# Two adaLN transformer layers with causal attention and routed expert feed-forward blocks

A Trainium2 kernel in raw Bass, and a series of changes to it. Each change is traced through the code, then its result is given.

The kernel runs two layers over 2048 tokens held in SBUF as 16 tiles of 128 rows. Each layer does layer norm, projection, causal attention in head groups of four, an output projection, a second norm, routing, expert products and a weighted gather back into `m.x`. Each stage is an `nc.Block` with one instruction stream per engine, and semaphores carry the order between the streams. Layer 0 walks its eight experts in blocks of 512 rows in `experts0`. Layer 1 walks tiles of 128 rows in `experts1`, with four `rows` and four `eo` slots, two slots of `hT`, `sg`, `hid` and `hidT`, paired PSUM banks `G`, `U`, `X` and `O`, and hardware loops on four queues.

## The inputs

The reference program's inputs, by name, type and shape:

~~~text
L0_attn_x: float32 [1, 2048, 128]
L0_attn_W_q: float32 [128, 128]
L0_attn_W_dkv: float32 [128, 32]
L0_attn_W_uk: float32 [32, 128]
L0_attn_W_uv: float32 [32, 128]
L0_attn_W_o: float32 [128, 128]
L0_attn_ln_gamma: float32 [32]
L0_attn_ln_beta: float32 [32]
L0_ffn_Wr: float32 [8, 128]
L0_ffn_W1: float32 [8, 128, 512]
L0_ffn_W2: float32 [8, 512, 128]
L0_c: float32 [1, 128]
L0_wmod: float32 [128, 768]
L1_attn_Wq: float32 [16, 8, 8]
L1_attn_Wk: float32 [16, 8, 8]
L1_attn_Wv: float32 [16, 8, 8]
L1_attn_Wo: float32 [128, 128]
L1_ffn_gate_w: float32 [8, 128]
L1_ffn_expert_gate: float32 [8, 352, 128]
L1_ffn_expert_up: float32 [8, 352, 128]
L1_ffn_expert_down: float32 [8, 128, 352]
L1_ffn_shared_gate: float32 [352, 128]
L1_ffn_shared_up: float32 [352, 128]
L1_ffn_shared_down: float32 [128, 352]
L1_c: float32 [1, 128]
L1_wmod: float32 [128, 768]
~~~

## The kernel

This version passes the check below. Parts that the changes do not touch are left out, as marked.

~~~python
import numpy as np
import concourse.bass as bass
from concourse import mybir
from concourse.alu_op_type import AluOpType as ALU
from contextlib import ExitStack
F32 = mybir.dt.float32
BF = mybir.dt.bfloat16
U32 = mybir.dt.uint32
I32 = mybir.dt.int32
ACT = mybir.ActivationFunctionType
AX = mybir.AxisListType
P = 128
T = 2048
D = 128
H, HD = 16, 8
TILES = T // P
CH = 512
NC4 = T // CH
TPC = CH // P
LAT = 32
E8 = 8
FF0, FF1 = 512, 352
EPS = 1e-5
NEG = -1e30
SCALE = float(1 / np.sqrt(np.float32(HD)))
GH = 4
NG = H // GH
SHIFT0 = 96
MXBUF = 3
# ... lines 30 to 33 left out
UNITS = [(g, Q if g % 2 == 0 else NC4 - 1 - Q) for g in range(NG) for Q in range(NC4)]
STEPS = [(g, Q, kb) for g, Q in UNITS for kb in range(TPC * (Q + 1))]
NU, NST = len(UNITS), len(STEPS)
UNIT = [UNITS.index(s[:2]) for s in STEPS]
FIRST = [UNIT.index(u) for u in range(NU)] + [NST]
LAST = [max(s for s, x in enumerate(STEPS) if x[0] == g) for g in range(NG)]
TURN_LAG = 3
def max_tiles(g, Q):
    return [(g, Q, j, qb, c) for qb in range(TPC) for j in range(GH) for c in range(Q + 1)]
def max_width(m):
    return CH if m[4] < m[1] else (m[3] + 1) * P
# ... lines 45 to 118 left out
ORDER, ROT = schedule()
NROT = len(ROT)
NORM_AT = {x: k for k, (kind, x) in enumerate(ROT) if kind == "norm"}
class Count:
    def __init__(self, sem):
        self.sem, self.value = sem, 0
# ... lines 125 to 127 left out
def setup(nc, m, w, dram):
    with ExitStack() as ctx:
        sb = lambda n, s, d=F32: ctx.enter_context(nc.sbuf_tensor(n, s, d))
# ... lines 131 to 147 left out
            def _(sp):
                for dst, src in small:
                    sp.dma_start(dst, src).then_inc(loads, 16)
                sp.wait_ge(memset_done, 4)
                for p in range(2):
                    for j in range(GH):
                        sp.dma_start(m.KS[p][SHIFT0:SHIFT0 + 2 * GH, j, :], dram["zo"][j]).then_inc(loads, 16)
                sp.wait_ge(memset_done, 5)
                sp.dma_start(dram["perm1"].rearrange("(b p) d -> p b d", p=P)[:, 0:20], m.xn[:, 0:1].to_broadcast([P, 20, D])).then_inc(loads, 16)
                sp.dma_start(dram["perm1"].rearrange("(b p) d -> p b d", p=P)[:, 20:40], m.xn[:, 0:1].to_broadcast([P, 20, D])).then_inc(loads, 16)
                sp.wait_ge(loads, 16 * (len(small) + 10))
            @block.scalar
            def _(act):
                act.wait_ge(loads, 16 * (len(small) + 10))
                act.activation(scol[:], ccol[:], ACT.Silu).then_inc(silu_done, 1)
            @block.tensor
            def _(pe):
                pe.wait_ge(bc_done, 2)
                for l in range(2):
                    for i, part in enumerate((0, 1, 3, 4)):
                        mm = pe.matmul(m.bank[0][:, 4 * l + i:4 * l + i + 1], wmod[l][:, part * D:(part + 1) * D],
                                       scol[:, l:l + 1], start=True, stop=True)
                mm.then_inc(cols_ready, 1)
                for l in range(2):
                    for i, part in enumerate((2, 5)):
                        mm = pe.matmul(m.bank[1][:, (2 * l + i) * D:(2 * l + i + 1) * D], sbc[:, l, :],
                                       wmod[l][:, part * D:(part + 1) * D], start=True, stop=True)
                mm.then_inc(rows_ready, 1)
# ... lines 176 to 229 left out
def layer_norm(nc, m, n):
    with ExitStack() as ctx:
        sb = lambda name, s, d=F32: ctx.enter_context(nc.sbuf_tensor(f"{name}_ln{n}", s, d))
# ... lines 233 to 238 left out
            def _(v):
                for b in range(TILES):
                    v.bn_stats(st[:, b], m.x[:, b]).then_inc(chain.sem, 1)
                v.wait_ge(chain.sem, chain.next(TILES))
                for b in range(TILES):
                    v.bn_aggr(mv[:, b], st[:, b]).then_inc(chain.sem, 1)
                v.wait_ge(chain.sem, chain.next(TILES))
                v.tensor_scalar(a[:], mv[:, :, 1], EPS, None, ALU.add).then_inc(var_ready, 1)
                v.wait_ge(var_ready, n + 1)
                reciprocal_root(v, (root_done, n + 1), chain, a[:], root[:], y[:], t[:])
                v.sem_inc(rstd_ready, 1)
                for b in range(0, TILES, 2):
                    v.tensor_scalar(m.xn[:, b], m.x[:, b], mv[:, b, 0:1], y[:, b:b + 1], ALU.subtract, ALU.mult).then_inc(xn_done, 1)
            @block.scalar
            def _(act):
                act.wait_ge(var_ready, n + 1)
                act.activation(root[:], a[:], ACT.Sqrt).then_inc(root_done, 1)
            @block.gpsimd
            def _(g):
                g.wait_ge(rstd_ready, n + 1)
                for b in range(1, TILES, 2):
                    g.tensor_scalar(m.xn[:, b], m.x[:, b], mv[:, b, 0:1], y[:, b:b + 1], ALU.subtract, ALU.mult).then_inc(xn_done, 1)
def project(nc, m, L, dram):
    with ExitStack() as ctx:
        sb = lambda name, s, d=F32: ctx.enter_context(nc.sbuf_tensor(f"{name}_pj{L}", s, d))
# ... lines 264 to 277 left out
        PA = (bank[5], bank[7])
        PB = (bank[6], bank[0])
# ... lines 280 to 282 left out
        with nc.Block() as block:
            @block.sync
            def _(sp):
                if L == 0:
                    for dst, key in ((cosT, "cos"), (sinT, "sin")):
                        for g in range(2 * H):
                            sp.dma_start(dst[4 * g:4 * g + 4, :], dram[key]).then_inc(tables, 16)
                for i, key in enumerate(("q_parts", "k_parts")):
                    sp.wait_ge(lo_done, s8 + NC4 * (i + 1))
                    for a3 in range(3):
                        dst = bass.AP(dram[f"{key}{L}"].tensor, a3 * HD * T, [[3 * HD * T, H], [T, HD], [1, T]])
                        sp.dma_start(dst, parts[i][a3][:]).then_inc(stored, 16)
                sp.wait_ge(stored, 96 * (L + 1))
            @block.tensor
            def _(pe):
                for c in range(NC4):
                    for t4 in range(TPC):
                        mm = pe.transpose(bank[c][:, t4 * P:(t4 + 1) * P], m.xn[:, c * TPC + t4], ident)
                    mm.then_inc(turned, 1)
                for c in range(NC4):
                    pe.wait_ge(ht_ready, s4 + c + 1)
                    if L == 0:
                        for b in range(c * TPC, (c + 1) * TPC):
                            mm = pe.matmul(bank[4][:, b * LAT:(b + 1) * LAT], hT[:, b * P:(b + 1) * P], m.wdkv[:], start=True, stop=True)
                        mm.then_inc(lat_ready, 1)
                def heads(s):
# ... lines 309 to 312 left out
                    if L == 0:
                        pe.matmul(PB[s % 2][:], (m.wqr, m.wukr)[i][:], rhs, start=True, stop=True)
                    mm = pe.matmul(PA[s % 2][:], ((m.wq, m.wuk)[i][:] if L == 0 else m.w1bd[:, i]), rhs, start=True, stop=True)
                    mm.then_inc(proj_ready, 1)
                for s in range(NC4):
# ... lines 318 to 324 left out
                for c in range(NC4):
                    if L == 0:
                        pe.wait_ge(latT_ready, c + 1)
                    for t4 in range(TPC):
                        b = c * TPC + t4
                        mm = pe.matmul(bank[1 + c][:, t4 * P:(t4 + 1) * P], (latT if L == 0 else hT)[:, b * P:(b + 1) * P],
                                       m.wuv[:] if L == 0 else m.w1bd[:, 2], start=True, stop=True)
                    mm.then_inc(v_ready, 1)
                for s in range(NC4, 2 * NC4):
                    heads(s)
            @block.scalar
            def _(act):
                for c in range(NC4):
                    act.wait_ge(turned, s4 + c + 1)
                    act.activation(hT[:, c * CH:(c + 1) * CH], bank[c][:], ACT.Identity, bias=m.modc[:, 4 * L:4 * L + 1],
                                   scale=m.modc[:, 4 * L + 1:4 * L + 2]).then_inc(ht_ready, 1)
# ... lines 341 to 408 left out
            def _(g):
                def low(s):
                    i, c = divmod(s, NC4)
                    g.wait_ge(mid_done, s8 + s + 1)
                    g.tensor_tensor(parts[i][2][:, c * CH:(c + 1) * CH], res[s % 2][:], parts[i][1][:, c * CH:(c + 1) * CH],
                                    ALU.subtract).then_inc(lo_done, 1)
                for s in range(2 * NC4):
                    i, c = divmod(s, NC4)
                    g.wait_ge(hi_done, s8 + s + 1)
                    if s >= 2:
                        g.wait_ge(lo_done, s8 + s - 1)
                    g.tensor_tensor(res[s % 2][:], qf[s % 2][:], parts[i][0][:, c * CH:(c + 1) * CH], ALU.subtract).then_inc(r_done, 1)
                    if s:
                        low(s - 1)
                low(2 * NC4 - 1)
def attention(nc, m, L, dram, weight_loads):
    with ExitStack() as ctx:
        sb = lambda name, s, d=F32: ctx.enter_context(nc.sbuf_tensor(f"{name}_at{L}", s, d))
        QS, KS = m.QS, m.KS
        VS = [sb(f"vs{p}", [P, TILES, GH, 32]) for p in range(2)]
# ... lines 429 to 447 left out
        RB, SB, UB = L * NROT, L * NST, L * NU
        GB = L * NG // 2
        with nc.Block() as block:
            @block.sync
            def _(sp):
# ... lines 453 to 461 left out
                load_group(1)
                for dst, src in weight_loads:
                    sp.dma_start(dst, src).then_inc(weights_in, 16)
                for item in ORDER:
# ... lines 466 to 476 left out
            def _(g):
                for p in range(2):
                    g.memset(VS[p][:], 0.).then_inc(vs_filled, 1)
                g.wait_ge(vs_filled, 4 * L + 2)
                for p in range(2):
                    g.memset(VS[p][:, :, :, HD:HD + 1], 1.).then_inc(vs_filled, 1)
                g.wait_ge(vs_filled, 4 * L + 4)
                for gg in range(NG):
                    p, i = gg % 2, gg // 2
                    if i:
                        g.wait_ge(av_done, 2 + SB + LAST[gg - 2] + 1)
                    g.memset(QS[p][SHIFT0:SHIFT0 + 32], 0.).then_inc(rows_zeroed[p], 1)
                    g.wait_ge(rows_zeroed[p], GB + i + 1)
                    g.tensor_copy(VS[p][:, :, :, 0:HD], m.vall[:, :, gg * GH * HD:(gg + 1) * GH * HD].rearrange(
                        "p b (h d) -> p b h d", d=HD)).then_inc(v_copied[p], 1)
                    g.wait_ge(v_copied[p], GB + i + 1)
            @block.tensor
            def _(pe):
# ... lines 495 to 497 left out
                def rotate(k):
# ... lines 499 to 501 left out
                    if kind == "max":
# ... lines 503 to 507 left out
                        pe.matmul(buf[:, 0:w], QS[p][:, j, (4 * Q + qb) * P:(4 * Q + qb + 1) * P],
                                  KS[p][:, j, c * CH:c * CH + w], start=True, stop=True).then_inc(mx_ready, 1)
                    elif kind == "turn":
                        pe.wait_ge(shift_split, UB + x + 1)
# ... lines 512 to 519 left out
                def scores(s, half):
# ... lines 521 to 524 left out
                    for y in range(2):
                        j = 2 * half + y
                        mm = pe.matmul(st[half][:, y, off:CH], KS[p][:, j, kb * P:(kb + 1) * P], QS[p][:, j, Q * CH + off:(Q + 1) * CH],
                                       start=True, stop=True, skip_group_check=diag)
                        if diag:
                            mm = pe.matmul(st[half][:, y, off:off + P], m.identb[:], m.maskTb[:], start=False, stop=True, skip_group_check=True)
                    mm.then_inc(st_ready[half], 1)
                def values(s):
# ... lines 533 to 540 left out
                    for j in range(GH):
                        mm = pe.matmul(avb[32 * j:32 * j + 32, off:CH], VS[p][:, kb, j, :], probs[:, s % 2, j, off:CH],
                                       start=kb == 0, stop=kb == TPC * Q + 3, tile_position=(0, 32 * j), skip_group_check=True)
                    mm.then_inc(av_done, 1)
                for item in ORDER:
# ... lines 546 to 573 left out
            def _(v):
                if L == 0:
                    v.sem_inc(mx_free, MXBUF)
                for k, (kind, x) in enumerate(ROT):
                    buf = mxb[k % MXBUF]
                    v.wait_ge(mx_ready, RB + k + 1)
                    if kind == "max":
# ... lines 581 to 589 left out
                        if (j, qb, c) == (GH - 1, TPC - 1, Q):
                            v.wait_ge(mx_free, RB + k + 1 + MXBUF)
                            v.tensor_reduce(mx[:, u % 4, :], mxp[:, u % 4, :, 0:Q + 1], AX.X, ALU.max, negate=True).then_inc(max_final, 1)
                            v.wait_ge(max_final, UB + u + 1)
                            ns = nsh[:, u % 4].rearrange("p q (j s) -> p (q j) s", s=2)
# ... lines 595 to 607 left out
def output_projection(nc, m, L):
    with ExitStack() as ctx:
        sb = lambda name, s, d=F32: ctx.enter_context(nc.sbuf_tensor(f"{name}_op{L}", s, d))
        rec = sb("rec", [P, TILES, H])
        att, attT = sb("att", [P, TILES, D]), sb("attT", [P, T])
        inv_done, att_ready, turned, attT_ready, o_ready, x_done = (m.sem("op_" + n) for n in "inv att turned attT o x".split())
        s4 = L * NC4
        with nc.Block() as block:
            @block.vector
            def _(v):
                v.reciprocal(rec[:], m.araw[:, :, :, HD]).then_inc(inv_done, 1)
                v.wait_ge(inv_done, L + 1)
                for c in range(NC4):
                    for b in range(c * TPC, (c + 1) * TPC):
                        v.tensor_tensor(att[:, b].rearrange("p (h d) -> p h d", d=HD), m.araw[:, b, :, 0:HD],
                                        rec[:, b].unsqueeze(2).to_broadcast([P, H, HD]), ALU.mult).then_inc(att_ready, 1)
                for c in range(NC4):
                    v.wait_ge(o_ready, s4 + c + 1)
                    xs = m.x[:, c * TPC:(c + 1) * TPC].rearrange("p b d -> p (b d)")
                    v.tensor_tensor(xs, xs, m.bank[4 + c][:], ALU.add).then_inc(x_done, 1)
            @block.tensor
            def _(pe):
                for c in range(NC4):
                    pe.wait_ge(att_ready, TPC * (s4 + c + 1))
                    for t4 in range(TPC):
                        mm = pe.transpose(m.bank[c][:, t4 * P:(t4 + 1) * P], att[:, c * TPC + t4], m.consts[:, C_ID:C_ID + P])
                    mm.then_inc(turned, 1)
                for c in range(NC4):
                    pe.wait_ge(attT_ready, s4 + c + 1)
                    for t4 in range(TPC):
                        b = c * TPC + t4
                        mm = pe.matmul(m.bank[4 + c][:, t4 * P:(t4 + 1) * P], attT[:, b * P:(b + 1) * P], m.wo[L][:], start=True, stop=True)
                    mm.then_inc(o_ready, 1)
            @block.scalar
            def _(act):
                for c in range(NC4):
                    act.wait_ge(turned, s4 + c + 1)
                    act.copy(attT[:, c * CH:(c + 1) * CH], m.bank[c][:]).then_inc(attT_ready, 1)
def route(nc, m, L, dram):
    with ExitStack() as ctx:
        sb = lambda name, s, d=F32: ctx.enter_context(nc.sbuf_tensor(f"{name}_rt{L}", s, d))
# ... lines 649 to 656 left out
        grid = sb("grid", [P, 40, E8])
        turned, ht_ready, logits_ready, counted = (m.sem("rt_" + n) for n in "turned ht logits counted".split())
        both_ready, exp_in, exp_out, pos_ready, scattered = (m.sem("rt_" + n) for n in "both exp_in exp_out pos scattered".split())
        k = m.rt_chain
        s4 = L * NC4
        C = m.consts
        iota = C[:, C_I8:C_I8 + E8].unsqueeze(1).to_broadcast(S3)
        bc = lambda a: a.unsqueeze(2).to_broadcast(S3)
        f2 = lambda a: a.rearrange("p b e -> p (b e)")
        with nc.Block() as block:
            @block.tensor
            def _(pe):
                for c in range(NC4):
                    for t4 in range(TPC):
                        mm = pe.transpose(m.bank[c][:, t4 * P:(t4 + 1) * P], m.xn[:, c * TPC + t4], C[:, C_ID:C_ID + P])
                    mm.then_inc(turned, 1)
                for c in range(NC4):
                    pe.wait_ge(ht_ready, s4 + c + 1)
                    for b in range(c * TPC, (c + 1) * TPC):
                        mm = pe.matmul(m.bank[4][:, b * E8:(b + 1) * E8], hT[:, b * P:(b + 1) * P], m.wr[L][:], start=True, stop=True)
                mm.then_inc(logits_ready, 1)
                pe.wait_ge(both_ready, 2 * L + 2)
                pe.matmul(m.bank[5][:, 0:P], C[:, C_UP:C_UP + P], f2(both[:]), start=True, stop=True)
                pe.matmul(m.bank[6][:, 0:P], ones[:], f2(both[:]), start=True, stop=True).then_inc(counted, 1)
            @block.scalar
            def _(act):
                for c in range(NC4):
                    act.wait_ge(turned, s4 + c + 1)
                    act.activation(hT[:, c * CH:(c + 1) * CH], m.bank[c][:], ACT.Identity, bias=m.modc[:, 4 * L + 2:4 * L + 3],
                                   scale=m.modc[:, 4 * L + 3:4 * L + 4]).then_inc(ht_ready, 1)
                act.wait_ge(exp_in, L + 1)
                if L == 0:
                    act.activation(ex[:], dif[:], ACT.Exp).then_inc(exp_out, 1)
                else:
                    act.activation(f2(val[:]), f2(val[:]), ACT.Exp).then_inc(exp_out, 1)
# ... lines 692 to 785 left out
            def _(g):
                for i in range(2):
                    g.wait_ge(pos_ready, 2 * L + i + 1)
                    for b in range(TILES):
                        g.indirect_dma_start(out=dram[f"perm{L}"], out_offset=bass.IndirectOffsetOnAxis(ap=m.pos[:, i, b:b + 1], axis=0),
                                             in_=m.xn[:, b], in_offset=None).then_inc(scattered, 16)
                g.wait_ge(scattered, (L + 1) * 32 * 16)
def experts0(nc, m, dram, w1, w2):
    with ExitStack() as ctx:
        sb = lambda name, s, d=F32: ctx.enter_context(nc.sbuf_tensor(f"{name}_f0", s, d))
# ... lines 796 to 799 left out
        loaded, stored = [m.sem(f"f0_loaded{i}") for i in range(3)], [m.sem(f"f0_stored{i}") for i in range(2)]
        turned, ht_ready, up_ready, hid_ready, down_ready, eo_ready = (m.sem("f0_" + n) for n in "turned ht up hid down eo".split())
        FB = FF0 // P
        bank = m.bank
        view = lambda t, e: t.rearrange("(b p) d -> p b d", p=P)[:, e * TPC:(e + 1) * TPC]
        with nc.Block() as block:
            @block.sync
            def _(sp):
                for e in range(E8 + 2):
                    if e < E8:
                        if e >= 3:
                            sp.wait_ge(turned, e - 2)
                        sp.dma_start(rows[e % 3][:], view(dram["perm0"], e)).then_inc(loaded[e % 3], 16)
                    if e >= 2:
                        sp.wait_ge(eo_ready, e - 1)
                        sp.dma_start(view(dram["eo0"], e - 2), eo[e % 2][:]).then_inc(stored[e % 2], 16)
                for i in range(2):
                    sp.wait_ge(stored[i], 16 * E8 // 2)
            @block.tensor
            def _(pe):
                def turn(e):
                    pe.wait_ge(loaded[e % 3], 16 * (e // 3 + 1))
                    for t4 in range(TPC):
                        mm = pe.transpose(bank[e % 2][:, t4 * P:(t4 + 1) * P], rows[e % 3][:, t4], m.consts[:, C_ID:C_ID + P])
                    mm.then_inc(turned, 1)
                turn(0)
                for e in range(E8):
                    pe.wait_ge(ht_ready, e + 1)
                    for f in range(FB):
                        if e:
                            pe.wait_ge(hid_ready, (e - 1) * FB + f + 1)
                        pe.matmul(bank[2 + f][:], w1[:, e, f * P:(f + 1) * P], hT[e % 2][:], start=True, stop=True).then_inc(up_ready, 1)
                    if e + 1 < E8:
                        turn(e + 1)
                    if e >= 2:
                        pe.wait_ge(eo_ready, e - 1)
                    for t4 in range(TPC):
                        for f in range(FB):
                            if t4 == 0:
                                pe.wait_ge(hid_ready, e * FB + f + 1)
                            mm = pe.matmul(bank[6 + e % 2][:, t4 * P:(t4 + 1) * P], hid[e % 2][:, f, t4 * P:(t4 + 1) * P], w2[:, e * FB + f],
                                           start=f == 0, stop=f == FB - 1)
                    mm.then_inc(down_ready, 1)
            @block.scalar
            def _(act):
                def modulate(e):
                    act.wait_ge(turned, e + 1)
                    act.activation(hT[e % 2][:], bank[e % 2][:], ACT.Identity, bias=m.modc[:, 2:3], scale=m.modc[:, 3:4]).then_inc(ht_ready, 1)
                modulate(0)
                for e in range(E8):
                    for f in range(FB):
                        if e >= 2 and f == 0:
                            act.wait_ge(down_ready, e - 1)
                        act.wait_ge(up_ready, e * FB + f + 1)
                        act.activation(hid[e % 2][:, f], bank[2 + f][:], ACT.Gelu).then_inc(hid_ready, 1)
                    if e + 1 < E8:
                        modulate(e + 1)
            @block.vector
            def _(v):
                for e in range(E8):
                    if e >= 2:
                        v.wait_ge(stored[e % 2], 16 * (e // 2))
                    v.wait_ge(down_ready, e + 1)
                    v.tensor_tensor(eo[e % 2][:], bank[6 + e % 2][:].rearrange("p (b d) -> p b d", d=D),
                                    m.gates[:, 1:2, :].to_broadcast([P, TPC, D]), ALU.mult).then_inc(eo_ready, 1)
BLOCKS1 = [(0, P), (P, P), (2 * P, FF1 - 2 * P)]
def shared_expert(nc, m, gw, uw, dw):
    with ExitStack() as ctx:
        sb = lambda name, s, d=F32: ctx.enter_context(nc.sbuf_tensor(f"{name}_sh", s, d))
        sg = [sb(f"sg{i}", [P, CH]) for i in range(2)]
        hid = [sb(f"hid{i}", [P, 3, CH]) for i in range(2)]
        tmp = [sb(f"tmp{i}", [P, TPC, D]) for i in range(2)]
        gu_ready, silu_done, hid_ready, down_ready, tmp_ready, x_done = (m.sem("sh_" + n) for n in "gu silu hid down tmp x".split())
        bank, S = m.bank, E8
        with nc.Block() as block:
            @block.tensor
            def _(pe):
                def down(c):
                    if c >= 2:
                        pe.wait_ge(tmp_ready, c - 1)
                    pe.wait_ge(hid_ready, 3 * c + 3)
                    for t4 in range(TPC):
                        for f, (o, w) in enumerate(BLOCKS1):
                            mm = pe.matmul(bank[4 + c % 2][:, t4 * P:(t4 + 1) * P], hid[c % 2][0:w, f, t4 * P:(t4 + 1) * P],
                                           dw[0:w, S, f], start=f == 0, stop=f == 2)
                    mm.then_inc(down_ready, 1)
                for c in range(NC4):
                    for f, (o, w) in enumerate(BLOCKS1):
                        n = 3 * c + f
                        if n >= 2:
                            pe.wait_ge(hid_ready, n - 1)
                        for z, wt in enumerate((gw, uw)):
                            mm = pe.matmul(bank[2 * (n % 2) + z][0:w], wt[:, S, o:o + w], m.hT[:, c * CH:(c + 1) * CH], start=True, stop=True)
                        mm.then_inc(gu_ready, 1)
                    if c:
                        down(c - 1)
                down(NC4 - 1)
            @block.scalar
            def _(act):
                for n in range(3 * NC4):
                    w = BLOCKS1[n % 3][1]
                    if n >= 2:
                        act.wait_ge(hid_ready, n - 1)
                    act.wait_ge(gu_ready, n + 1)
                    act.activation(sg[n % 2][0:w], bank[2 * (n % 2)][0:w], ACT.Silu).then_inc(silu_done, 1)
            @block.vector
            def _(v):
                def finish(c):
                    v.wait_ge(down_ready, c + 1)
                    v.tensor_tensor(tmp[c % 2][:], bank[4 + c % 2][:].rearrange("p (b d) -> p b d", d=D),
                                    m.gates[:, 3:4, :].to_broadcast([P, TPC, D]), ALU.mult).then_inc(tmp_ready, 1)
                    v.wait_ge(tmp_ready, c + 1)
                    xs = m.x[:, c * TPC:(c + 1) * TPC]
                    v.tensor_tensor(xs, xs, tmp[c % 2][:], ALU.add).then_inc(x_done, 1)
                    v.wait_ge(x_done, c + 1)
                for n in range(3 * NC4):
                    c, f = divmod(n, 3)
                    w = BLOCKS1[f][1]
                    if c >= 2 and f == 0:
                        v.wait_ge(down_ready, c - 1)
                    v.wait_ge(silu_done, n + 1)
                    v.tensor_tensor(hid[c % 2][0:w, f], bank[2 * (n % 2) + 1][0:w], sg[n % 2][0:w], ALU.mult).then_inc(hid_ready, 1)
                    if f == 2 and c:
                        finish(c - 1)
                finish(NC4 - 1)
def experts1(nc, m, dram, gw, uw, dw):
    with ExitStack() as ctx:
        sb = lambda name, s, d=F32: ctx.enter_context(nc.sbuf_tensor(f"{name}_f1", s, d))
        rows = [sb(f"rows{i}", [P, D]) for i in range(4)]
        hT = [sb(f"hTt{i}", [P, P]) for i in range(2)]
        sg = [sb(f"sg{i}", [P, FF1]) for i in range(2)]
        hid = [sb(f"hid{i}", [P, FF1]) for i in range(2)]
        hidT = [sb(f"hidT{i}", [P, 3, P]) for i in range(2)]
        eo = [sb(f"eo{i}", [P, D]) for i in range(4)]
        loaded, stored = [m.sem(f"f1_loaded{i}") for i in range(4)], [m.sem(f"f1_stored{i}") for i in range(4)]
        (turned, ht_ready, gu_ready, silu_done, hid_ready, hid_turned, hidT_ready, down_ready, eo_ready) = (
            m.sem("f1_" + n) for n in "turned ht gu silu hid hid_turned hidT down eo".split())
        G, U, X, O = m.bank[0:2], m.bank[2:4], m.bank[4:6], m.bank[6:8]
        N, ident = RTILES1, m.consts[:, C_ID:C_ID + P]
        with nc.Block() as block:
            @block.sync
            def _(sp):
                def load(n, z, q):
                    sp.dma_start(rows[z][:], dram["perm1"][bass.ds(n * P, P)]).then_inc(loaded[z], 16)
                def store(n, z):
                    sp.wait_ge(eo_ready, n + 1)
                    sp.dma_start(dram["eo1"][bass.ds(n * P, P)], eo[z][:]).then_inc(stored[z], 16)
                for n in range(4):
                    load(n, n, 0)
                with sp.Fori(0, N // 4 - 1) as i:
                    for z in range(4):
                        store(4 * i + z, z)
                        sp.wait_ge(turned, 4 * i + z + 1)
                        load(4 * i + 4 + z, z, i + 1)
                for n in range(N - 4, N):
                    store(n, n % 4)
                for z in range(4):
                    sp.wait_ge(stored[z], 16 * (N // 4))
            @block.tensor
            def _(pe):
                expert = lambda n: pe.value_load(m.tile_expert[0:1, bass.ds(n, 1)], min_val=0, max_val=E8 - 1)
                def turn(z, q):
                    pe.wait_ge(loaded[z], 16 * (q + 1))
                    pe.transpose(X[z % 2][:, 0:P], rows[z][:], ident).then_inc(turned, 1)
                def gate_up(n, z):
                    e = expert(n)
                    pe.wait_ge(ht_ready, n + 1)
                    pe.matmul(G[z % 2][:, 0:FF1], hT[z % 2][:], gw[:, bass.ds(e, 1), :], start=True, stop=True)
                    pe.matmul(U[z % 2][:, 0:FF1], hT[z % 2][:], uw[:, bass.ds(e, 1), :], start=True, stop=True).then_inc(gu_ready, 1)
                def turn_hidden(n, z, later=True):
                    if later:
                        pe.wait_ge(ht_ready, n + 3)
                    pe.wait_ge(hid_ready, n + 1)
                    for f, (o, w) in enumerate(BLOCKS1):
                        mm = pe.transpose(X[z % 2][0:w, (f + 1) * P:(f + 2) * P], hid[z % 2][:, o:o + w], ident)
                    mm.then_inc(hid_turned, 1)
                def down(n, z, reused=True):
                    e = expert(n)
                    if reused:
                        pe.wait_ge(eo_ready, n - 1)
                    pe.wait_ge(hidT_ready, n + 1)
                    for f, (o, w) in enumerate(BLOCKS1):
                        mm = pe.matmul(O[z % 2][:, 0:P], hidT[z % 2][0:w, f], dw[0:w, bass.ds(e, 1), f], start=f == 0, stop=f == 2)
                    mm.then_inc(down_ready, 1)
                turn(0, 0)
                turn(1, 0)
                gate_up(0, 0)
                for n in range(1, 5):
                    turn((n + 1) % 4, (n + 1) // 4)
                    gate_up(n, n % 4)
                    turn_hidden(n - 1, (n - 1) % 4)
                    if n >= 2:
                        down(n - 2, (n - 2) % 4, n >= 4)
                with pe.Fori(1, N // 4 - 1) as i:
                    for z in range(1, 5):
                        turn((z + 1) % 4, i + (z + 1) // 4)
                        gate_up(4 * i + z, z % 4)
                        turn_hidden(4 * i + z - 1, (z - 1) % 4)
                        down(4 * i + z - 2, (z - 2) % 4)
                for n in range(N - 3, N):
                    if n + 1 < N:
                        turn((n + 1) % 4, (n + 1) // 4)
                    gate_up(n, n % 4)
                    turn_hidden(n - 1, (n - 1) % 4, n + 1 < N)
                    down(n - 2, (n - 2) % 4)
                turn_hidden(N - 1, 3, False)
                down(N - 2, 2)
                down(N - 1, 3)
            @block.scalar
            def _(act):
                def modulate(n, z):
                    act.wait_ge(turned, n + 1)
                    act.activation(hT[z % 2][:], X[z % 2][:, 0:P], ACT.Identity, bias=m.modc[:, 6:7], scale=m.modc[:, 7:8]).then_inc(ht_ready, 1)
                def silu(n, z, reused=True):
                    if reused:
                        act.wait_ge(hid_ready, n - 1)
                    act.wait_ge(gu_ready, n + 1)
                    act.activation(sg[z % 2][:], G[z % 2][:, 0:FF1], ACT.Silu).then_inc(silu_done, 1)
                modulate(0, 0)
                for n in range(4):
                    modulate(n + 1, n + 1)
                    silu(n, n, n >= 2)
                with act.Fori(1, N // 4 - 1) as i:
                    for z in range(4):
                        modulate(4 * i + z + 1, z + 1)
                        silu(4 * i + z, z)
                for n in range(N - 4, N):
                    if n + 1 < N:
                        modulate(n + 1, n + 1)
                    silu(n, n)
            @block.vector
            def _(v):
                def hidden(n, z):
                    v.wait_ge(silu_done, n + 1)
                    v.tensor_tensor(hid[z % 2][:], U[z % 2][:, 0:FF1], sg[z % 2][:], ALU.mult).then_inc(hid_ready, 1)
                def hidden_turned(n, z):
                    v.wait_ge(hid_turned, n + 1)
                    v.tensor_copy(hidT[z % 2][:], X[z % 2][:, P:4 * P].rearrange("p (f t) -> p f t", t=P)).then_inc(hidT_ready, 1)
                def finish(n, z, q, reused=True):
                    if reused:
                        v.wait_ge(stored[z % 4], 16 * q)
                    v.wait_ge(down_ready, n + 1)
                    v.tensor_tensor(eo[z % 4][:], O[z % 2][:, 0:P], m.gates[:, 3], ALU.mult).then_inc(eo_ready, 1)
                hidden(0, 0)
                for n in range(1, 6):
                    hidden(n, n)
                    hidden_turned(n - 1, n - 1)
                    if n >= 2:
                        finish(n - 2, n - 2, 0, False)
                with v.Fori(1, N // 4 - 1) as i:
                    for z in range(2, 6):
                        hidden(4 * i + z, z)
                        hidden_turned(4 * i + z - 1, z - 1)
                        finish(4 * i + z - 2, z - 2, i)
                for n in range(N - 2, N):
                    hidden(n, n)
                    hidden_turned(n - 1, n - 1)
                    finish(n - 2, n - 2, (n - 2) // 4)
                hidden_turned(N - 1, N - 1)
                finish(N - 2, 2, (N - 2) // 4)
                finish(N - 1, 3, (N - 1) // 4)
def combine(nc, m, L, dram, out):
    with ExitStack() as ctx:
        sb = lambda name, s, d=F32: ctx.enter_context(nc.sbuf_tensor(f"{name}_cb{L}", s, d))
        got = sb("got", [P, 2, TILES, D])
        gathered, added, written = [m.sem(f"cb_gathered{c}") for c in range(NC4)], m.sem("cb_added"), m.sem("cb_written")
        with nc.Block() as block:
            @block.gpsimd
            def _(g):
                for c in range(NC4):
                    for b in range(c * TPC, (c + 1) * TPC):
                        for i in range(2):
                            g.indirect_dma_start(out=got[:, i, b], out_offset=None, in_=dram[f"eo{L}"],
                                                 in_offset=bass.IndirectOffsetOnAxis(ap=m.pos[:, i, b:b + 1], axis=0)).then_inc(gathered[c], 16)
            @block.vector
            def _(v):
                for c in range(NC4):
                    v.wait_ge(gathered[c], 128 * (L + 1))
                    for i in range(2):
                        for b in range(c * TPC, (c + 1) * TPC):
                            v.scalar_tensor_tensor(m.x[:, b], got[:, i, b], m.wt[:, i, b:b + 1], m.x[:, b], ALU.mult, ALU.add).then_inc(added, 1)
                        v.wait_ge(added, (L * NC4 + c) * 2 * TPC + (i + 1) * TPC)
            if L == 1:
                @block.sync
                def _(sp):
                    for c in range(NC4):
                        sp.wait_ge(added, (NC4 + c + 1) * 2 * TPC)
                        sp.dma_start(out[0].rearrange("(b p) d -> p b d", p=P)[:, c * TPC:(c + 1) * TPC], m.x[:, c * TPC:(c + 1) * TPC]).then_inc(written, 16)
                    sp.wait_ge(written, 16 * NC4)
class Memory:
    def __init__(self, nc, ctx):
        sb = lambda n, s, d=F32: ctx.enter_context(nc.sbuf_tensor(n, s, d))
        self.sems = {}
        self.new_sem = lambda n: ctx.enter_context(nc.semaphore(n))
# ... lines 1094 to 1106 left out
        self.st = [ctx.enter_context(nc.psum_tensor(f"st{i}", [P, 2, CH], F32)) for i in range(2)]
        self.mxb = [ctx.enter_context(nc.psum_tensor(f"mx{i}", [P, CH], F32)) for i in range(MXBUF)]
        self.avb = ctx.enter_context(nc.psum_tensor("av", [P, CH], F32))
        self.bank = [self.st[0][:, 0], self.st[0][:, 1], self.st[1][:, 0], self.st[1][:, 1]] + [b[:] for b in self.mxb] + [self.avb[:]]
        self.ln_chain, self.pj_chain, self.rt_chain = (Count(self.sem(n)) for n in ("ln_chain", "pj_chain", "rt_chain"))
        self.weights_total = 0
    def sem(self, name):
        if name not in self.sems:
            self.sems[name] = self.new_sem(name)
        return self.sems[name]
def adaln_two_layers(nc, *aps):
    dram = dict(zip(INPUTS, aps))
    out = aps[-1]
    for L in range(2):
        for key in ("q_parts", "k_parts"):
            dram[f"{key}{L}"] = nc.dram_tensor(f"{key}{L}", [H * 3 * HD, T], BF).ap()
        for key, n in (("perm", (ROWS0, ROWS1)), ("eo", (ROWS0, ROWS1))):
            dram[f"{key}{L}"] = nc.dram_tensor(f"{key}{L}", [n[L], D], F32).ap()
    with ExitStack() as ctx:
        m = Memory(nc, ctx)
        setup(nc, m, None, dram)
        for L in range(2):
            layer_norm(nc, m, 2 * L)
            project(nc, m, L, dram)
            with ExitStack() as wctx:
                sb = lambda n, s: wctx.enter_context(nc.sbuf_tensor(n, s, F32))
                if L == 0:
                    w1, w2 = sb("w1_sb", [P, E8, FF0]), sb("w2_sb", [P, E8 * FF0 // P, D])
                    weight_loads = [(w1[:], dram["w1"].rearrange("e d f -> d e f"))] + [
                        (w2[:, 4 * e:4 * e + 4], dram["w2"][e].rearrange("(k p) d -> p k d", p=P)) for e in range(E8)]
                else:
                    gw, uw, dw = sb("gw_sb", [P, E8 + 1, FF1]), sb("uw_sb", [P, E8 + 1, FF1]), sb("dw_sb", [P, E8 + 1, 3, D])
                    weight_loads = [(gw[:], dram["gw"]), (uw[:], dram["uw"]), (dw[:], dram["dw"])]
                m.weights_total += len(weight_loads)
                attention(nc, m, L, dram, weight_loads)
                output_projection(nc, m, L)
                layer_norm(nc, m, 2 * L + 1)
                m.hT = wctx.enter_context(nc.sbuf_tensor(f"hT{L}", [P, T], F32))
                route(nc, m, L, dram)
                if L == 0:
                    experts0(nc, m, dram, w1, w2)
                else:
                    shared_expert(nc, m, gw, uw, dw)
                    experts1(nc, m, dram, gw, uw, dw)
            combine(nc, m, L, dram, out)
INPUTS = ["x", "consts", "cos", "sin", "zo", "c0", "wmod0", "c1", "wmod1", "wq0", "wdkv", "wuk", "wuv", "wo0", "ln_gamma",
          "ln_beta", "wr0", "w1", "w2", "wq1", "wk1", "wv1", "wo1", "wr1", "gw", "uw", "dw"]
def layout(i):
    a = {k: np.asarray(v) for k, v in i.items()}
    q = np.arange(P)
    consts = np.zeros((P, C_W), np.float32)
    consts[:, C_ID:C_ID + P] = np.eye(P)
    consts[:, C_MN:C_MN + P] = np.where(q[None, :] <= q[:, None], 0, NEG)
    consts[:, C_MT:C_MT + P] = np.where(q[:, None] <= q[None, :], 0, NEG)
    consts[:, C_UP:C_UP + P] = q[:, None] < q[None, :]
    consts[:, C_BD:C_BD + P] = q[:, None] // HD == q[None, :] // HD
    consts[:, C_I8:C_I8 + E8] = np.arange(E8) - E8
# ... lines 1164 to 1175 left out
    return {
# ... lines 1177 to 1179 left out
        "ln_gamma": a["L0_attn_ln_gamma"][:, None], "ln_beta": a["L0_attn_ln_beta"][:, None], "wr0": a["L0_ffn_Wr"].T,
        "w1": a["L0_ffn_W1"], "w2": a["L0_ffn_W2"], "wq1": a["L1_attn_Wq"].reshape(P, HD), "wk1": a["L1_attn_Wk"].reshape(P, HD),
        "wv1": a["L1_attn_Wv"].reshape(P, HD), "wo1": a["L1_attn_Wo"], "wr1": a["L1_ffn_gate_w"].T,
        "gw": both("L1_ffn_expert_gate", "L1_ffn_shared_gate"), "uw": both("L1_ffn_expert_up", "L1_ffn_shared_up"),
        "dw": dw.reshape(E8 + 1, 3, P, D).transpose(2, 0, 1, 3)}
def kernel(**inputs):
    import concourse.bacc as bacc
    from concourse.bass_utils import run_bass_kernel_spmd
    nc = bacc.Bacc("TRN2", target_bir_lowering=False, num_devices=1)
    arrays, args = {}, []
    laid = layout(inputs)
    for name in INPUTS:
        a = np.ascontiguousarray(laid[name])
        arrays[f"in_{name}_dram"] = a
        args.append(nc.dram_tensor(f"in_{name}_dram", a.shape, mybir.dt.from_np(a.dtype), kind="ExternalInput").ap())
    args.append(nc.dram_tensor("out_0_dram", (1, T, D), F32, kind="ExternalOutput").ap())
# ... lines 1196 to 1199 left out
~~~

## The check

Each version is built for the chip and then run in the instruction-level simulator with its race detector on. The run must end, and the outputs must be finite and agree with the reference within bounds. A version can fail by a data race (a PSUM bank conflict among them), a semaphore race, a deadlock, NaN or inf, wrong values, a read of memory that it has not written, or a refusal by the build. The simulator fills memory that was never written with NaN and refuses most reads of bytes that still belong to an earlier tile.

## Change 1, to the kernel above

~~~diff
--- before.py
+++ after.py
@@ -1132,8 +1132,9 @@
                 sb = lambda n, s: wctx.enter_context(nc.sbuf_tensor(n, s, F32))
                 if L == 0:
                     w1, w2 = sb("w1_sb", [P, E8, FF0]), sb("w2_sb", [P, E8 * FF0 // P, D])
-                    weight_loads = [(w1[:], dram["w1"].rearrange("e d f -> d e f"))] + [
-                        (w2[:, 4 * e:4 * e + 4], dram["w2"][e].rearrange("(k p) d -> p k d", p=P)) for e in range(E8)]
+                    weight_loads = [(w1[:], dram["w1"].rearrange("e d f -> d e f")),
+                                    (w2[:, 0:16], dram["w2"][0:4].rearrange("e (k p) d -> p (e k) d", p=P)),
+                                    (w2[:, 16:32], dram["w2"][4:8].rearrange("e (k p) d -> p (e k) d", p=P))]
                 else:
                     gw, uw, dw = sb("gw_sb", [P, E8 + 1, FF1]), sb("uw_sb", [P, E8 + 1, FF1]), sb("dw_sb", [P, E8 + 1, 3, D])
                     weight_loads = [(gw[:], dram["gw"]), (uw[:], dram["uw"]), (dw[:], dram["dw"])]
~~~

The eight per-expert DMAs that load `w2` in layer 0 become two DMAs of four experts each, with `e` and `k` merged into one destination dimension. Two things are to be checked: whether each merged `(e k)` block lands at the index `e * FB + f` that `experts0` reads from `w2`, and whether the count awaited on `weights_in` equals what the shorter `weight_loads` list delivers.

`w2` is `[P, E8 * FF0 // P, D]`, so it holds 32 blocks of 128 columns, and each expert in DRAM has 512 rows. With `p=P`, `k` takes 4 values and steps 128 rows, while `e` steps 512 rows, which is four steps of `k`. The merged `(e k)` is therefore one dimension of 16 with a uniform step, and its entry `4 * e + k` holds rows 128k to 128k + 127 of that expert. Experts 4 to 7 fill blocks 16 to 31 in the same order. `FB` is 512 // 128 = 4, so `w2[:, e * FB + f]` reads exactly those rows. The slices `0:16` and `16:32` do not overlap, and `p` stays the leading dimension in SBUF.

`weight_loads` now has three entries, each issued once with `.then_inc(weights_in, 16)`, so layer 0 delivers 48. The tally is `m.weights_total += len(weight_loads)`, taken from the same list before `attention` is called: 3 after layer 0 and 6 after layer 1, whose three entries bring the semaphore to 96. Entries and tally move together.

Verdict: it passes the check.

Result: the version passed the check.

## Change 2, to the kernel above

~~~diff
--- before.py
+++ after.py
@@ -946,12 +946,17 @@
                     sp.dma_start(dram["eo1"][bass.ds(n * P, P)], eo[z][:]).then_inc(stored[z], 16)
                 for n in range(4):
                     load(n, n, 0)
-                with sp.Fori(0, N // 4 - 1) as i:
+                for n in range(4):
+                    sp.wait_ge(turned, n + 1)
+                    load(n + 4, n, 1)
+                    if n >= 2:
+                        store(n - 2, n - 2)
+                with sp.Fori(1, N // 4 - 1) as i:
                     for z in range(4):
-                        store(4 * i + z, z)
                         sp.wait_ge(turned, 4 * i + z + 1)
                         load(4 * i + 4 + z, z, i + 1)
-                for n in range(N - 4, N):
+                        store(4 * i + z - 2, (z - 2) % 4)
+                for n in range(N - 6, N):
                     store(n, n % 4)
                 for z in range(4):
                     sp.wait_ge(stored[z], 16 * (N // 4))
~~~

The sync queue of `experts1` now issues each `load` ahead of a `store` that trails by two tiles, with the prologue, loop and tail re-cut to match. Two things are to be checked: whether the delayed `store` calls leave no cycle of waits among `turned`, `eo_ready` and `stored`, and whether every tile is loaded and stored exactly once, in its own `rows` or `eo` slot.

`store(n, z)` awaits `eo_ready` at n + 1 and is now issued behind `load` of tile n + 6, whose guard is `turned` at n + 3. On the tensor queue the turn of tile n + 2 follows `down(n - 2)`, which awaits `eo_ready` at n - 3. That count comes from `finish(n - 4)`, which needs tile n - 8 stored; the sync queue has by then issued stores through n - 1. The store itself needs `finish(n)`: `down(n)` follows the turn of tile n + 3, whose load is already issued, and its `stored` count belongs to tile n - 4. Every wait points at work issued earlier, so no cycle closes.

Loads cover 0 to 3, 4 to 7, then 8 to N - 1 in the loop. Stores cover 0 and 1, then 2 to N - 7, then N - 6 to N - 1. Tile `4 * i + z - 2` uses `(z - 2) % 4`, its residue, and `rows[z]` is reloaded only after `turned` counts its transpose. Each `stored[z]` receives N // 4 increments of 16, as the last wait asks.

Verdict: it passes the check.

Result: the version passed the check.

## Change 3, on top of change 1

~~~diff
--- before.py
+++ after.py
@@ -966,15 +966,14 @@
                     pe.wait_ge(ht_ready, n + 1)
                     pe.matmul(G[z % 2][:, 0:FF1], hT[z % 2][:], gw[:, bass.ds(e, 1), :], start=True, stop=True)
                     pe.matmul(U[z % 2][:, 0:FF1], hT[z % 2][:], uw[:, bass.ds(e, 1), :], start=True, stop=True).then_inc(gu_ready, 1)
-                def turn_hidden(n, z, later=True):
+                def down(n, z, reused=True, later=True):
+                    e = expert(n)
+                    pe.wait_ge(hid_ready, n + 1)
                     if later:
                         pe.wait_ge(ht_ready, n + 3)
-                    pe.wait_ge(hid_ready, n + 1)
                     for f, (o, w) in enumerate(BLOCKS1):
                         mm = pe.transpose(X[z % 2][0:w, (f + 1) * P:(f + 2) * P], hid[z % 2][:, o:o + w], ident)
                     mm.then_inc(hid_turned, 1)
-                def down(n, z, reused=True):
-                    e = expert(n)
                     if reused:
                         pe.wait_ge(eo_ready, n - 1)
                     pe.wait_ge(hidT_ready, n + 1)
@@ -987,23 +986,17 @@
                 for n in range(1, 5):
                     turn((n + 1) % 4, (n + 1) // 4)
                     gate_up(n, n % 4)
-                    turn_hidden(n - 1, (n - 1) % 4)
-                    if n >= 2:
-                        down(n - 2, (n - 2) % 4, n >= 4)
+                    down(n - 1, (n - 1) % 4, n >= 3)
                 with pe.Fori(1, N // 4 - 1) as i:
                     for z in range(1, 5):
                         turn((z + 1) % 4, i + (z + 1) // 4)
                         gate_up(4 * i + z, z % 4)
-                        turn_hidden(4 * i + z - 1, (z - 1) % 4)
-                        down(4 * i + z - 2, (z - 2) % 4)
+                        down(4 * i + z - 1, (z - 1) % 4)
                 for n in range(N - 3, N):
                     if n + 1 < N:
                         turn((n + 1) % 4, (n + 1) // 4)
                     gate_up(n, n % 4)
-                    turn_hidden(n - 1, (n - 1) % 4, n + 1 < N)
-                    down(n - 2, (n - 2) % 4)
-                turn_hidden(N - 1, 3, False)
-                down(N - 2, 2)
+                    down(n - 1, (n - 1) % 4)
                 down(N - 1, 3)
             @block.scalar
             def _(act):
@@ -1032,31 +1025,24 @@
                 def hidden(n, z):
                     v.wait_ge(silu_done, n + 1)
                     v.tensor_tensor(hid[z % 2][:], U[z % 2][:, 0:FF1], sg[z % 2][:], ALU.mult).then_inc(hid_ready, 1)
-                def hidden_turned(n, z):
+                def finish(n, z, q, reused=True):
                     v.wait_ge(hid_turned, n + 1)
                     v.tensor_copy(hidT[z % 2][:], X[z % 2][:, P:4 * P].rearrange("p (f t) -> p f t", t=P)).then_inc(hidT_ready, 1)
-                def finish(n, z, q, reused=True):
                     if reused:
                         v.wait_ge(stored[z % 4], 16 * q)
                     v.wait_ge(down_ready, n + 1)
                     v.tensor_tensor(eo[z % 4][:], O[z % 2][:, 0:P], m.gates[:, 3], ALU.mult).then_inc(eo_ready, 1)
                 hidden(0, 0)
-                for n in range(1, 6):
+                for n in range(1, 5):
                     hidden(n, n)
-                    hidden_turned(n - 1, n - 1)
-                    if n >= 2:
-                        finish(n - 2, n - 2, 0, False)
+                    finish(n - 1, n - 1, 0, False)
                 with v.Fori(1, N // 4 - 1) as i:
-                    for z in range(2, 6):
+                    for z in range(1, 5):
                         hidden(4 * i + z, z)
-                        hidden_turned(4 * i + z - 1, z - 1)
-                        finish(4 * i + z - 2, z - 2, i)
-                for n in range(N - 2, N):
+                        finish(4 * i + z - 1, z - 1, i)
+                for n in range(N - 3, N):
                     hidden(n, n)
-                    hidden_turned(n - 1, n - 1)
-                    finish(n - 2, n - 2, (n - 2) // 4)
-                hidden_turned(N - 1, N - 1)
-                finish(N - 2, 2, (N - 2) // 4)
+                    finish(n - 1, n - 1, (n - 1) // 4)
                 finish(N - 1, 3, (N - 1) // 4)
 def combine(nc, m, L, dram, out):
     with ExitStack() as ctx:
~~~

In `experts1`, `turn_hidden` is folded into `down` and `hidden_turned` into `finish`, so each tile's hidden transpose, down product and scaling run one tile behind `gate_up`. Two things are to be checked: whether `modulate` raises `ht_ready` to every count that `down` awaits, through the last tile, and whether `hidT`, `O` and `eo` are each free before `finish` or `down` rewrites them.

`modulate` runs once per tile: tile 0, tiles 1 to 4, tiles 5 to N - 4 in `act.Fori`, and N - 3 to N - 1 under `if n + 1 < N`. So `ht_ready` ends at N. `down(n, ...)` awaits `ht_ready` at n + 3 whenever `later` is true, its default. In the version it starts from, the tail passed `n + 1 < N` and `False`; here `down(n - 1, (n - 1) % 4)` passes neither. At n = N - 2 the wait is for N and is met. At n = N - 1 it is for N + 1, one more than ACT ever adds.

PE stops there before the transposes of tile N - 2. DVE, in `finish(N - 2)`, awaits `hid_turned` at N - 1 and finds N - 2. SP therefore waits on `eo_ready` for that tile's store. `down(N - 1, 3)` has the same fault, awaiting N + 2, but stands later on PE.

The slots hold: `finish(n - 1)` awaits `down_ready` at n before `hidT` is rewritten, `down` awaits `eo_ready` at n - 1 for `O`, and `stored` guards `eo`. The kernel deadlocks.

Verdict: it deadlocks.

Result: the version deadlocked.

~~~text
DeadlockException: Deadlock detected!
simulate(): machine quiescent with 12 timeline(s) still parked — deadlock:
  The program has branches, so an instruction said to be still to come may never run.
  Core 0: PE is stuck at I-15755 (Matmult, kernel.py:975): f1_ht (Sem205) is 40 and must be >= 41. Everything found on this core that adds to it has run; ACT I-15892 (Activation, kernel.py:1005) is the last in program order.
  Core 0: ACT is stuck at I-16007 (EventSemaphore, just after kernel.py:1010): barrier_Pool_Activation_PE_DVE_SP_release (Sem97) is 0 and must be >= 1. PL I-16016 (EventSemaphore, just before kernel.py:1058) would add 4, but comes 1 instruction after I-16015, where PL is stuck; 1 more instruction would add to it.
[cut]
~~~

## Change 4, to the kernel above

~~~diff
--- before.py
+++ after.py
@@ -994,8 +994,7 @@
                     for z in range(1, 5):
                         turn((z + 1) % 4, i + (z + 1) // 4)
                         gate_up(4 * i + z, z % 4)
-                        turn_hidden(4 * i + z - 1, (z - 1) % 4)
-                        down(4 * i + z - 2, (z - 2) % 4)
+                        down(4 * i + z - 1, (z - 1) % 4)
                 for n in range(N - 3, N):
                     if n + 1 < N:
                         turn((n + 1) % 4, (n + 1) // 4)
~~~

Inside the tensor queue's `pe.Fori` in `experts1`, the calls to `turn_hidden` and the two-tile-late `down` are replaced by one call to `down` for the preceding tile. Two things are to be checked: whether `hid_turned` and `hidT_ready` reach the counts awaited for every tile in the loop, and whether `down` runs once per tile, in order, across the prologue, loop and tail.

`hid_turned` is raised only in `turn_hidden`, and `hidT_ready` only in `hidden_turned`, which awaits `hid_turned` at n + 1. The prologue calls `turn_hidden` for tiles 0 to 3, so `hid_turned` is 4 when the loop starts. Its first pass, i = 1 and z = 1, turns tile 6, runs `gate_up(5, 1)` and enters `down(4, 0)`. The `eo_ready` wait there, at 3, is met by `finish(2)`. The next wait is `hidT_ready` at 5.

DVE has copied tiles 0 to 3, so `hidT_ready` is 4. It finishes `hidden(5)` and enters `hidden_turned(4)`, awaiting `hid_turned` at 5. The next `turn_hidden` on PE is in the tail, behind the loop. PE waits for DVE's copy, and DVE waits for PE's transpose: the circle is closed.

The order of tiles is wrong too. The prologue runs `down` for 0, 1 and 2, the loop for 4 to N - 5, and the tail begins again at N - 5, so tile 3 is skipped and N - 5 repeated. PE stops at the loop's first `down`, before that shows.

Verdict: it deadlocks.

Result: the version deadlocked.

~~~text
DeadlockException: Deadlock detected!
simulate(): machine quiescent with 8 timeline(s) still parked — deadlock:
  Core 0: PE waits for DVE, DVE waits for PE.
  The program has branches, so an instruction said to be still to come may never run.
  Core 0: PE is stuck at I-16208 (FusedRegOps, just before kernel.py:982): f1_hidT (Sem210) is 4 and must be >= 5. DVE I-15910 (TensorCopy, kernel.py:1036) would add 1, but DVE is stuck at it; 7 more instructions would add to it.
  Core 0: DVE is stuck at I-15910 (TensorCopy, kernel.py:1036): f1_hid_turned (Sem209) is 4 and must be >= 5. PE I-15584 (Matmult, kernel.py:974) would add 1, but comes 80 instructions after I-16208, where PE is stuck; 3 more instructions would add to it.
[cut]
~~~

## Change 5, on top of change 1

~~~diff
--- before.py
+++ after.py
@@ -1133,8 +1133,7 @@
                 if L == 0:
                     w1, w2 = sb("w1_sb", [P, E8, FF0]), sb("w2_sb", [P, E8 * FF0 // P, D])
                     weight_loads = [(w1[:], dram["w1"].rearrange("e d f -> d e f")),
-                                    (w2[:, 0:16], dram["w2"][0:4].rearrange("e (k p) d -> p (e k) d", p=P)),
-                                    (w2[:, 16:32], dram["w2"][4:8].rearrange("e (k p) d -> p (e k) d", p=P))]
+                                    (w2[:], dram["w2"].rearrange("e (k p) d -> p (e k) d", p=P))]
                 else:
                     gw, uw, dw = sb("gw_sb", [P, E8 + 1, FF1]), sb("uw_sb", [P, E8 + 1, FF1]), sb("dw_sb", [P, E8 + 1, 3, D])
                     weight_loads = [(gw[:], dram["gw"]), (uw[:], dram["uw"]), (dw[:], dram["dw"])]
~~~

The two DMAs that each load half of `w2` in layer 0 become one DMA over all eight experts. Two things are to be checked: whether the single `e (k p) d -> p (e k) d` view puts each block where `experts0` reads `w2[:, e * FB + f]`, and whether the wait on `weights_in` matches the two entries now in `weight_loads` and the running `m.weights_total`.

The source has eight experts of 512 rows, and the destination `w2[:]` is 32 blocks of 128 columns on 128 partitions. In `e (k p) d -> p (e k) d` with `p=P`, `k` steps 128 rows and `e` steps 512, four times as far, so `(e k)` is one dimension of 32 with a uniform step. Entry `4 * e + k` holds rows 128k to 128k + 127 of expert `e`. `experts0` has `FB` = 512 // 128 = 4 and reads `w2[:, e * FB + f]`, the same index. Partitions are the leading dimension of 128, so by the Trainium skill's page "DMA: Bandwidth & Descriptors" the copy spreads over 16 engines. That is 8 partitions times 32 runs of 512 bytes, 256 data descriptors each, far below the 65,535 it allows.

`weight_loads` has two entries, and `sp.dma_start(dst, src).then_inc(weights_in, 16)` runs once for each, so layer 0 delivers 32. `m.weights_total += len(weight_loads)` counts the same list: 2 after layer 0, then 5 with layer 1's three, against 80 on the semaphore. Both sides shrink together.

Verdict: it passes the check.

Result: the version passed the check.
